# A change to a kernel

A Trainium2 kernel in raw Bass for eight cores. Each change is traced through the code before it is run; then its result is given, and at the end why.

## The inputs

From the reference program:

~~~python
kernel_name = 'mk_xattn_seq_d4_seqx_r4_e7bea6'
~~~

The reference program's inputs, by name, type and shape, before any split over the cores:

~~~text
x: float32 [8, 112, 256]
ctx_1024: float32 [8, 375, 256]
L0_xattn_sa_wq: float32 [256, 256]
L0_xattn_sa_bq: float32 [256]
L0_xattn_sa_wk: float32 [256, 256]
L0_xattn_sa_bk: float32 [256]
L0_xattn_sa_wv: float32 [256, 256]
L0_xattn_sa_bv: float32 [256]
L0_xattn_sa_wo: float32 [256, 256]
L0_xattn_sa_bo: float32 [256]
L0_xattn_ca_wq: float32 [256, 256]
L0_xattn_ca_bq: float32 [256]
L0_xattn_ca_wk: float32 [256, 256]
L0_xattn_ca_bk: float32 [256]
L0_xattn_ca_wv: float32 [256, 256]
L0_xattn_ca_bv: float32 [256]
L0_xattn_ca_wo: float32 [256, 256]
L0_xattn_ca_bo: float32 [256]
L0_xattn_ln1_g: float32 [256]
L0_xattn_ln1_b: float32 [256]
L0_xattn_ln2_g: float32 [256]
L0_xattn_ln2_b: float32 [256]
L0_xattn_ln3_g: float32 [256]
L0_xattn_ln3_b: float32 [256]
L0_xattn_router_w: float32 [256, 8]
L0_xattn_router_b: float32 [8]
L0_xattn_e_w1: float32 [8, 256, 1024]
L0_xattn_e_b1: float32 [8, 1024]
L0_xattn_e_w2: float32 [8, 1024, 256]
L0_xattn_e_b2: float32 [8, 256]
L1_xattn_ln1_g: float32 [256]
L1_xattn_ln1_b: float32 [256]
L1_xattn_ln2_g: float32 [256]
L1_xattn_ln2_b: float32 [256]
L1_xattn_ln3_g: float32 [256]
L1_xattn_ln3_b: float32 [256]
L1_xattn_a1_wq: float32 [256, 256]
L1_xattn_a1_wk: float32 [256, 256]
L1_xattn_a1_wv: float32 [256, 256]
L1_xattn_a1_wo: float32 [256, 256]
L1_xattn_a1_bo: float32 [256]
L1_xattn_a2_wq: float32 [256, 256]
L1_xattn_a2_wk: float32 [256, 256]
L1_xattn_a2_wv: float32 [256, 256]
L1_xattn_a2_wo: float32 [256, 256]
L1_xattn_a2_bo: float32 [256]
L1_xattn_ff_w1: float32 [256, 2048]
L1_xattn_ff_b1: float32 [2048]
L1_xattn_ff_w2: float32 [1024, 256]
L1_xattn_ff_b2: float32 [256]
L1_xattn_d_q1: float32 [1]
L1_xattn_d_k1: float32 [1]
L1_xattn_d_v1: float32 [1]
L1_xattn_d_w1: float32 [1]
L1_xattn_d_q2: float32 [1]
L1_xattn_d_k2: float32 [1]
L1_xattn_d_v2: float32 [1]
L1_xattn_d_w2: float32 [1]
L2_xattn_ln_g: float32 [256]
L2_xattn_ln_b: float32 [256]
L2_xattn_wq: float32 [256, 1024]
L2_xattn_bq: float32 [1024]
L2_xattn_wkv: float32 [256, 2048]
L2_xattn_bkv: float32 [2048]
L2_xattn_wo: float32 [1024, 256]
L2_xattn_bo: float32 [256]
L3_xattn_ln1_g: float32 [256]
L3_xattn_ln1_b: float32 [256]
L3_xattn_attn_qkv_w: float32 [768, 256]
L3_xattn_attn_qkv_b: float32 [768]
L3_xattn_attn_proj_w: float32 [256, 256]
L3_xattn_attn_proj_b: float32 [256]
L3_xattn_ln2_g: float32 [256]
L3_xattn_ln2_b: float32 [256]
L3_xattn_q_w: float32 [256, 256]
L3_xattn_q_b: float32 [256]
L3_xattn_k_w: float32 [256, 256]
L3_xattn_k_b: float32 [256]
L3_xattn_v_w: float32 [256, 256]
L3_xattn_v_b: float32 [256]
L3_xattn_ca_proj_w: float32 [256, 256]
L3_xattn_ca_proj_b: float32 [256]
L3_xattn_ln3_g: float32 [256]
L3_xattn_ln3_b: float32 [256]
L3_xattn_fc_w: float32 [1024, 256]
L3_xattn_fc_b: float32 [1024]
L3_xattn_proj_w: float32 [256, 1024]
L3_xattn_proj_b: float32 [256]
~~~

## The kernel

This version passes the check below. Parts that the changes do not touch are left out, as marked.

~~~python
from contextlib import ExitStack
import concourse.bass as bass
from concourse import mybir
F32 = mybir.dt.float32
BF16 = mybir.dt.bfloat16
F16 = mybir.dt.float16
U32 = mybir.dt.uint32
ALU = mybir.AluOpType
ACT = mybir.ActivationFunctionType
AX = mybir.AxisListType
NCORES = 8
T, D, M = 112, 256, 375
H = 16
HD, HD2 = D // H, 64
HT = 8
KT = D // 128
C, MC = 3, M // 3
E, FF = 8, 1024
FT = FF // 128
NG, GM = 2, FT // 2
MAGIC = 1.5 * 2.0 ** 23
EPS = 1e-5
NRING = 4
NP = 5
NT = 3
SLOTS = 4
HOME = [0, 1, 2, 3, "ff", "attn", 0, 1]
SLOT = KT * FF + FT * D
COLS = {}
# ... lines 30 to 44 left out
NCOL = sum(n for _, n in COLS.values())
ROWS = {name: i for i, name in enumerate([
# ... lines 47 to 49 left out
NROW = len(ROWS)
WEIGHTS = {
# ... lines 52 to 62 left out
    def __init__(self, name, kind, pre=None, res=None, quant=None, causal=False, cross=False, replace=False, **w):
        self.name, self.kind, self.pre, self.res = name, kind, pre, res
        self.quant, self.causal, self.cross, self.replace, self.w = quant, causal, cross, replace, w
        self.wide = kind == "wide"
        self.hd = HD2 if self.wide else HD
        self.per = 1 if cross else 4
        self.slots = H // self.per
        self.keys = M if cross else T
        self.chunk, self.chunks = (MC, C) if cross else (T, 1)
        self.halves = 2
# ... lines 73 to 78 left out
ROUTE = Layer("route", "route", pre=("L0_xattn_ln2_g", "L0_xattn_ln2_b"), replace=True)
L0LN = Layer("L0ln", "norm", pre=("L0_xattn_ln3_g", "L0_xattn_ln3_b"))
# ... lines 81 to 93 left out
L3CA = Layer("L3ca", "attn", pre=("L3_xattn_ln2_g", "L3_xattn_ln2_b"), res="L3_xattn_ca_proj_b", cross=True,
             q=("L3_xattn_q_w", 0), k=("L3_xattn_k_w", 0), v=("L3_xattn_v_w", 0), o=("L3_xattn_ca_proj_w", 0),
             bq=("L3_xattn_q_b", 0), bk=("L3_xattn_k_b", 0), bv=("L3_xattn_v_b", 0))
L3FF = Layer("L3ff", "gelu", pre=("L3_xattn_ln3_g", "L3_xattn_ln3_b"), res="L3_xattn_proj_b",
             w1=("L3_xattn_fc_w", 0), w2=("L3_xattn_proj_w", 0), b1=("L3_xattn_fc_b", 0))
LAYERS = [L0SA, L0CA, ROUTE, L0LN, L1A1, L1A2, L1FF, L2AT, L3SA, L3CA, L3FF]
BEFORE = {L.name: LAYERS[i - 1] for i, L in enumerate(LAYERS) if i}
SELF_ORDER = {
    "plain": "k0 q0 k1 s0 mx0 q1 s1 mx1 ex0 ex1 v s2 mx2 ve tp0 s3 mx3 rs0 te0 ex2 | tp1 av0 te1 ex3 | tp2 av1 te2 fin0 rs1 |"
             " tp3 av2 te3 tro0 | av3 |",
    "wide": "q0 q1 s0 mx0 q2 s1 mx1 ex0 q3 ex1 s2 mx2 tp0 s3 mx3 rs0 te0 ex2 | tp1 av0 te1 ex3 | tp2 av1 te2 fin0 rs1 |"
            " tp3 av2 te3 tro0 | av3 wh |",
    "quant": "k0 q0 v s0 mx0 s1 mx1 ve ex0 k1 q1 rc0 ex1 s2 mx2 sp0 rc1 s3 mx3 tp0 ex2 sp1 te0 | ex3 rc2 tp1 av0 sp2 te1 |"
             " rc3 tp2 av1 sp3 te2 fin0 | tp3 av2 te3 tro0 | av3 |",
}
def attention_steps(L, gap=(), after=(), fill=()):
    fill = list(fill)
# ... lines 111 to 131 left out
    else:
        for part in SELF_ORDER["wide" if L.wide else "quant" if L.quant else "plain"].split("|"):
            for word in part.split():
                kind = word.rstrip("0123456789")
                out.append((kind, L) + ((int(word[len(kind):]),) if len(kind) < len(word) else ()))
            out += fill.pop(0) if fill else []
    return out + [x for f in fill for x in f] + [("fin", L, 1), ("tro", L, 1)] + ([] if L.cross or L.wide else [("wh", L)]) + [("wo", L)]
def hidden_steps(L, gap=(), after=(), fill=()):
    fill = list(fill)
    out = [("ln", L)] + list(gap) + [("trx", L, 0), ("trx", L, 1), ("xb", L)] + list(after)
    for m in range(FT + 2):
        if m < FT:
            out += [("fg", L, m), ("fa", L, m)] if L.kind == "geglu" else [("fa", L, m)]
        if m >= 2:
            out.append(("f2", L, m - 2))
        if fill:
            out += fill.pop(0)
    return out + [("fx", L)]
def expert_steps(fill):
    out, groups = [], [(e, g) for e in range(E) for g in range(NG)]
    for i in range(len(groups) + 1):
# ... lines 153 to 163 left out
def context(L):
    keys = [[("kc", L, mt), ("kce", L, mt)] for mt in range(KT)]
    values = [[("vc", L, c), ("vce", L, c)] for c in range(C)]
    return keys, values
# ... lines 168 to 190 left out
RING = {"trx", "ctr", "q", "k", "v", "kc", "vc", "k2", "v2", "s", "tro", "wo", "fg", "fa", "eh", "bt", "rt1", "rt2", "rt3"}
EMPTIED_BY = {"v": "ve", "kc": "kce", "vc": "vce", "k2": "k2e", "v2": "v2e", "s": "ex"}
class Plan:
    def __init__(self):
        self.steps = network_steps()
        self.ring = self.order(lambda k, L: k in RING)
        self.slot = self.order(lambda k, L: k == "s")
        self.norm = self.order(lambda k, L: k in ("ln", "cl"))
        self.normed = self.order(lambda k, L: k == "ln")
        self.xb = self.order(lambda k, L: k == "xb")
        self.part = self.order(lambda k, L: k == "v2e" or k in ("ve", "kce", "vce") and not L.quant or k == "q" and L.cross and not L.quant)
        self.int = self.order(lambda k, L: k in ("q", "k", "ve", "kce", "vce") and bool(L.quant))
        self.raw_mask = self.order(lambda k, L: k == "k" and bool(L.quant))
        self.masked_q = self.order(lambda k, L: k == "qm")
        self.summed = self.order(lambda k, L: k == "rc")
        self.quant_max = self.order(lambda k, L: k == "mx" and bool(L.quant))
# ... lines 207 to 209 left out
                by = ("dve", "act") if not st[1].cross else ("act",)
                for eng in by:
                    counts[eng] += 1
                self.scaled[st[1].name, st[2]] = {eng: counts[eng] for eng in by}
        self.tp_act = self.order(lambda k, L: k == "te" and not L.quant)
        self.fin = self.order(lambda k, L: k == "fin")
        self.inverse = self.order(lambda k, L: k == "rs")
        self.y = self.order(lambda k, L: k in ("ew", "fx"))
        self.gate = self.order(lambda k, L: k == "fg")
    def order(self, wanted):
        out = {}
        for st in self.steps:
            if wanted(st[0], st[1]):
                out[self.key(st)] = len(out)
        return out
    @staticmethod
    def key(st):
        return (st[0], st[1].name if st[1] else "moe") + st[2:]
D_NAMES = ["L1_xattn_d_q1", "L1_xattn_d_k1", "L1_xattn_d_v1", "L1_xattn_d_w1",
           "L1_xattn_d_q2", "L1_xattn_d_k2", "L1_xattn_d_v2", "L1_xattn_d_w2"]
def network(nc, t, out):
    plan = Plan()
    steps, key_of = plan.steps, plan.key
    with ExitStack() as ctx:
        def sb(name, shape, dt=F32):
            return ctx.enter_context(nc.sbuf_tensor(name, shape, dt))
        def sem(name):
            return ctx.enter_context(nc.semaphore(name))
        def bank(name, dt=F32):
            return ctx.enter_context(nc.psum_tensor(name, [128, 512 if dt == F32 else 1024], dt))
        ident, ident16, identh = sb("ident", [128, 128]), sb("ident16", [128, 128], BF16), sb("identh", [128, 128], F16)
# ... lines 241 to 251 left out
        def col(name, i=0, n=1):
            return cols[:, COLS[name][0] + i:COLS[name][0] + i + n]
        def row(name):
            return rows[:, ROWS[name], :]
# ... lines 256 to 262 left out
        def span(buf, at, k, n):
            return buf[:, at:at + k * n].rearrange("p (k n) -> p k n", k=k)
# ... lines 265 to 277 left out
        LATE = [(2, L1_ATTN), (3, ["L2_xattn_wkv"]), ("ff", ["L1_xattn_ff_w1", "L1_xattn_ff_w2"]),
# ... lines 279 to 284 left out
                k, n = WEIGHTS[name][0] // 128, WEIGHTS[name][1]
                weight[name] = span(buf, at, k, n)
                at += k * n
        w_in = {name: sem("in_" + name) for name in weight}
        expert_in = [sem(f"expert_in{e}") for e in range(E)]
        x, xb, xn = sb("x", [T, D]), sb("xb", [T, D]), sb("xn", [T, D])
        hT = sb("hT", [128, KT, T])
        cT, ctok, cnT = sb("cT", [128, KT, M]), sb("ctok", [T, D]), sb("cnT", [128, KT, T])
        stats, mv, nrm = sb("stats", [T, 2, 6]), sb("mv", [T, 2, 2]), sb("nrm", [T, 2, 2])
        qT = sb("qT", [128, 8, T])
        qS = sb("q_split", [128, KT, 2, T], F16)
        qI = sb("q_int", [128, KT, T], BF16)
        raw = sb("raw", [128, 2, M])
# ... lines 298 to 307 left out
        P = sb("P", [128, NP, 4 * T])
        w2_low = sb("w2_low", [128, FT * D], F16)
        PT = sb("P_turned", [128, NT, 2 * 4 * T + 16], F16)
        PTI = PT[:].bitcast(BF16)
# ... lines 312 to 314 left out
        OT = sb("OT", [128, 8, T])
        hid = sb("hid", [128, 2, FT, T])
# ... lines 317 to 329 left out
        ring = [bank(f"ring{i}") for i in range(NRING)]
        TP = [bank(f"turned{i}") for i in range(2)]
        O = [bank(f"attn_out{i}") for i in range(2)]
        Y = O
        s = {n: sem(n) for n in [
            "ident_in", "cols_in", "half_in", "x_in", "ctx_in", "ctok_in", "rows_in", "route_in", "tables_done", "rows_done", "pad_done",
            "ring_full", "xb_done", "pool_chain", "dve_chain", "act_chain", "stat_done", "rstd_done", "xn_done", "ctok_normed",
            "part_done", "clipped", "int_done", "int_act", "q_masked", "max_done", "rq_done", "rc_done", "whole_max", "scaled_dve",
            "scaled_act", "tp_done", "tp_hi", "turned", "av_done",
            "inverse_done", "fin_done", "y_full", "y_free", "hid_split", "w2_high", "w2_split", "b1_high", "b1_split", "gate_full", "rt_max", "rt_exp", "rt_gap", "rt_w", "comb_done", "stored"]}
        ring_free = [sem(f"ring_free{i}") for i in range(NRING)]
        def ring_bank(key):
            return ring[plan.ring[key] % NRING]
        def ring_mark(key):
            return ring_free[plan.ring[key] % NRING]
        def wait_full(eng, key):
            eng.wait_ge(s["ring_full"], plan.ring[key] + 1)
        def wait_emptied(eng, key):
            u = plan.ring[key]
            eng.wait_ge(ring_free[u % NRING], u // NRING + 1)
        def wait_bank(eng, key):
            u = plan.ring[key]
            if u >= NRING:
                eng.wait_ge(ring_free[u % NRING], u // NRING)
        def wait_x(eng, L):
            if L is L0SA:
                eng.wait_ge(s["x_in"], 16)
            elif L is L0LN:
                eng.wait_ge(s["y_free"], plan.y["ew", "moe", E - 1] + 1)
            else:
                B = BEFORE[L.name]
                if B is L0LN:
                    eng.wait_ge(s["xn_done"], plan.normed["ln", B.name] + 1)
                elif "o" in B.w:
                    wait_emptied(eng, ("wo", B.name))
                else:
                    eng.wait_ge(s["y_free"], plan.y["fx", B.name] + 1)
        def wait_hT(eng, L, kind="trx"):
            for kt in range(KT):
                wait_emptied(eng, (kind, L.name, kt))
        def wait_weight(eng, w):
            eng.wait_ge(w_in[w[0]], 16)
        def wait_turned(eng, j):
            eng.wait_ge(s["turned"], j + 1)
        def wait_scaled(eng, L, n):
            for by, count in plan.scaled[L.name, n].items():
                eng.wait_ge(s["scaled_" + by], count)
        def wtile(w, kt, c0, n):
            return weight[w[0]][:, kt, w[1] + c0:w[1] + c0 + n]
        def parity(L):
            return LAYERS.index(L) % 2
        by_slot = {j: k for k, j in plan.slot.items()}
        def slot_before(j, back):
            return by_slot[j - back]
        layer_of = {L.name: L for L in LAYERS}
        def inv_delta(L, which):
            i = 4 * (L.quant - 1) + "qkvw".index(which)
            return dinv[:, i:i + 1]
        def raw_slot(key):
            return plan.int[key] % 2
        def wait_raw(eng, key):
            eng.wait_ge(s["int_done"], plan.int[key] - 1)
            done = sum(before[0] == "k" and v < plan.int[key] - 1 for before, v in plan.int.items())
            if done:
                eng.wait_ge(s["int_act"], done)
        def quant_source(st):
            kind, L = st[0], st[1]
            ringkey = ({"ve": "v", "kce": "kc", "vce": "vc"}.get(kind, kind), L.name) + st[2:]
            p, n = {"q": (128, T), "k": (128, T), "ve": (T, D), "kce": (128, M), "vce": (MC, D)}[kind]
            return ringkey, p, n, kind[0]
        def scores_in(L, n):
            return L.per * L.keys
        def load(sp, name):
            sp.dma_start(weight[name], t[name].rearrange("(k p) n -> p k n", p=128)).then_inc(w_in[name], 16)
        def load_expert(sp, e):
            for name, place in zip(("L0_xattn_e_w1", "L0_xattn_e_w2"), expert[e]):
                sp.dma_start(place, t[name][e].rearrange("(k p) n -> p k n", p=128)).then_inc(expert_in[e], 16)
        with nc.Block() as block:
            @block.sync
            def _(sp):
# ... lines 410 to 426 left out
                load(sp, "L0_xattn_router_w")
                sp.dma_start(ctok[:], t["ctx_1024"][0:T, :]).then_inc(s["ctok_in"], 16)
                sp.dma_start(iota[:], t["iota"]).then_inc(s["route_in"], 16)
                sp.dma_start(rb_row[:], t["L0_xattn_router_b"].rearrange("(o e) -> o e", o=1).to_broadcast([T, E])
# ... lines 431 to 436 left out
                for name in ("L3_xattn_k_w", "L3_xattn_v_w"):
                    load(sp, name)
                wait_full(sp, ("wo", "L0ca"))
                load_expert(sp, HOME.index("attn"))
                for e in range(SLOTS + 2, E):
                    sp.wait_ge(s["y_full"], plan.y["ew", "moe", HOME.index(HOME[e])] + 1)
                    load_expert(sp, e)
                for place, names in LATE:
                    last_use = E - 1 - HOME[::-1].index(place)
                    sp.wait_ge(s["y_full"], plan.y["ew", "moe", last_use] + 1)
                    for name in names:
                        load(sp, name)
                sp.wait_ge(s["y_free"], plan.y["fx", "L3ff"] + 1)
                sp.dma_start(out, x[:]).then_inc(s["stored"], 16)
                sp.wait_ge(s["stored"], 16)
            @block.tensor
            def _(pe):
                pe.wait_ge(s["ident_in"], 16)
                for st in steps:
                    kind, L, a, key = st[0], st[1], st[2:], key_of(st)
# ... lines 457 to 459 left out
                    if kind in ("trx", "ctr"):
                        src = ctok if kind == "ctr" else xn if L.pre else x
                        if kind == "ctr":
                            pe.wait_ge(s["ctok_normed"], 1)
                        elif L.pre:
                            pe.wait_ge(s["xn_done"], plan.normed["ln", L.name] + 1)
                        else:
                            wait_x(pe, L)
                        kt, = a
                        pe.transpose(to[:, 0:T], src[:, kt * 128:(kt + 1) * 128], ident[0:T, 0:T]).then_inc(s["ring_full"], 1)
                    elif kind in ("q", "k", "k2", "fg", "fa"):
                        m, = a
                        src = cnT if kind == "k2" else hT
                        w = L.w["w1" if kind[0] == "f" else kind[0]]
                        c0 = m * 128 + (FF if kind == "fg" else 0)
                        wait_weight(pe, w)
                        for i in range(2 if kind == "q" and L.wide else 1):
                            c = c0 + (m + i) * 128 if kind == "q" and L.wide else c0
                            for kt in range(KT):
                                wait_emptied(pe, ("ctr" if kind == "k2" else "trx", L.name, kt))
                                last = pe.matmul(to[:, i * T:(i + 1) * T], wtile(w, kt, c, 128), src[:, kt, :], start=kt == 0, stop=kt == KT - 1)
                        last.then_inc(s["ring_full"], 1)
                    elif kind in ("v", "v2"):
                        src, c0, n = (cnT, a[0] * D, D) if kind == "v2" else (hT, 0, D)
                        wait_weight(pe, L.w["v"])
                        for kt in range(KT):
                            wait_emptied(pe, ("ctr" if kind == "v2" else "trx", L.name, kt))
                            last = pe.matmul(to[0:T, 0:n], src[:, kt, :], wtile(L.w["v"], kt, c0, n),
                                             start=kt == 0, stop=kt == KT - 1)
                        last.then_inc(s["ring_full"], 1)
                    elif kind == "kc":
                        pe.wait_ge(s["ctx_in"], 16)
# ... lines 492 to 597 left out
                    elif kind == "tro":
                        half, = a
                        nk = 4 if L.wide else 1
                        pe.wait_ge(s["fin_done"], plan.fin["fin", L.name, half] + 1)
                        for i in range(nk):
                            last = pe.transpose(to[:, i * T:(i + 1) * T], Osb[:, half, i * 128:(i + 1) * 128], ident[0:T, 0:T])
                        last.then_inc(s["ring_full"], 1)
                    elif kind in ("wh", "wo"):
                        nk = 8 if L.wide else KT
                        key = ("wo", L.name)
                        half, to = int(kind == "wo"), ring_bank(key)
                        if kind == "wh":
                            wait_bank(pe, key)
                            wait_weight(pe, L.w["o"])
                        wait_emptied(pe, ("tro", L.name, half))
                        for kt in range(half * nk // 2, (half + 1) * nk // 2):
                            last = pe.matmul(to[0:T, 0:D], OT[:, kt, :], wtile(L.w["o"], kt, 0, D), start=kt == 0, stop=kt == nk - 1)
                        if half:
                            last.then_inc(s["ring_full"], 1)
                    elif kind == "f2":
                        m, = a
                        wait_emptied(pe, ("fa", L.name, m))
                        wait_weight(pe, L.w["w2"])
                        last = pe.matmul(Y[0][0:T, 0:D], hid[:, 0, m, :], wtile(L.w["w2"], m, 0, D), start=m == 0, stop=m == FT - 1)
                        if m == FT - 1:
                            last.then_inc(s["y_full"], 1)
                    elif kind == "eh":
                        e, g = a
                        at = e * FT + g * GM
                        pe.wait_ge(s["b1_split"], 1)
                        pe.matmul(to[:, 0:GM * T].rearrange("p (m n) -> p m n", m=GM), b1_parts[:],
                                  tile_rows[:, at:at + GM].unsqueeze(2).to_broadcast([128, GM, T]), start=True, stop=False)
                        pe.wait_ge(expert_in[e], 32)
                        wait_hT(pe, ROUTE)
                        for i in range(GM):
                            m = g * GM + i
                            for kt in range(KT):
                                last = pe.matmul(to[:, i * T:(i + 1) * T], expert[e][0][:, kt, m * 128:(m + 1) * 128],
                                                 hT[:, kt, :], start=False, stop=i == GM - 1 and kt == KT - 1)
                        last.then_inc(s["ring_full"], 1)
                    elif kind == "ey":
                        e, g = a
                        pe.wait_ge(s["hid_split"], e * NG + g + 1)
                        if g == 0 and e >= 2:
                            pe.wait_ge(s["y_free"], plan.y["ew", "moe", e - 2] + 1)
                        pe.wait_ge(s["w2_split"], e * NG + g + 1)
                        for m in range(g * GM, (g + 1) * GM):
# ... lines 645 to 652 left out
                    elif kind == "rt1":
                        wait_hT(pe, L)
                        wait_weight(pe, ("L0_xattn_router_w", 0))
                        for kt in range(KT):
                            last = pe.matmul(to[0:T, 0:E], hT[:, kt, :], router_w[:, kt, :], start=kt == 0, stop=kt == KT - 1)
                        last.then_inc(s["ring_full"], 1)
                    elif kind == "rt2":
                        pe.wait_ge(s["comb_done"], 1)
                        pe.transpose(to[0:E, 0:T], comb[:], ident[0:T, 0:T]).then_inc(s["ring_full"], 1)
                    elif kind == "rt3":
                        wait_emptied(pe, ("rt2", L.name))
                        pe.wait_ge(s["route_in"], 80)
                        pe.matmul(to[0:T, 0:D], cbT, eb2[:], start=True, stop=True).then_inc(s["ring_full"], 1)
            @block.scalar
            def _(act):
                act.wait_ge(s["pad_done"], 1)
                act.activation(touched[:], neghalf[:], ACT.Exp)
                for st in steps:
                    kind, L, a, key = st[0], st[1], st[2:], key_of(st)
                    if kind in RING and kind not in EMPTIED_BY:
                        frm = ring_bank(key)
                    if kind == "cols":
                        act.wait_ge(s["cols_in"], 16)
                    elif kind == "tables":
                        act.wait_ge(s["tables_done"], 1)
                    elif kind in ("ve", "kce", "vce") and L.quant:
                        ringkey, p, n, which = quant_source(st)
                        i = raw_slot(key)
                        wait_full(act, ringkey)
                        if plan.int[key] >= 2:
                            wait_raw(act, key)
                        act.activation(raw[0:p, i, 0:n], ring_bank(ringkey)[0:p, 0:n], ACT.Copy, bias=MAGIC,
                                       scale=inv_delta(L, which)[0:p]).then_inc(ring_mark(ringkey), 1)
                    elif kind == "k" and L.quant:
                        mt, = a
# ... lines 688 to 794 left out
                    elif kind == "rt2":
                        wait_full(act, key)
                        act.activation(cbT, frm[0:E, 0:T], ACT.Copy).then_inc(ring_mark(key), 1)
            @block.gpsimd
            def _(pool):
                chain = [0]
                def link(ins):
                    chain[0] += 1
                    ins.then_inc(s["pool_chain"], 1)
                    pool.wait_ge(s["pool_chain"], chain[0])
                pool.wait_ge(s["rows_in"], 16)
                link(pool.tensor_tensor(row("L0_xattn_ln1_b"), row("L0_xattn_ln1_b"), row("L0_xattn_ca_bo"), ALU.add))
                pool.wait_ge(s["pad_done"], 1)
                for st in steps:
                    kind, L, a, key = st[0], st[1], st[2:], key_of(st)
                    if kind == "cols":
                        pool.wait_ge(s["cols_in"], 16)
                    elif kind == "tables":
                        pool.wait_ge(s["tables_done"], 1)
                    elif kind == "xb" and L.replace:
                        pool.wait_ge(s["xn_done"], plan.normed["ln", L.name] + 1)
                        link(pool.tensor_tensor(xb[:], xn[:], row(L.pre[0]), ALU.mult))
                        pool.tensor_tensor(xb[:], xb[:], row(L.pre[1]), ALU.add).then_inc(s["xb_done"], 1)
                    elif kind == "xb":
                        if L.pre:
                            pool.wait_ge(s["xn_done"], plan.normed["ln", L.name] + 1)
                        else:
                            wait_x(pool, L)
                        pool.tensor_tensor(xb[:], x[:], row(L.res), ALU.add).then_inc(s["xb_done"], 1)
                    elif kind in ("ln", "cl"):
                        i = plan.norm[key]
                        pool.wait_ge(s["stat_done"], i + 1)
                        slot = kind == "cl"
                        pool.tensor_tensor(nrm[:, slot, 1:2], nrm[:, slot, 0:1], neghalf[0:T, :], ALU.pow).then_inc(s["rstd_done"], 1)
                    elif kind == "mx" and L.quant:
                        n, = a
                        j = plan.slot["s", L.name, n]
                        pool.wait_ge(s["whole_max"], plan.quant_max[key] + 1)
                        if j >= 4:
                            wait_emptied(pool, slot_before(j, 4))
                        pool.tensor_scalar(negm[:, j % 4, 0:L.per], negmax[:, j % 4, 0:L.per],
                                           dmul[0:T, 2 * (L.quant - 1):2 * L.quant - 1], None, ALU.mult).then_inc(s["max_done"], 1)
                    elif kind == "rc":
                        n, = a
                        j = plan.slot["s", L.name, n]
                        pool.wait_ge(s["rc_done"], plan.summed[key] + 1)
                        if plan.summed[key] >= 4:
                            before = slot_before(j, 4)
                            wait_scaled(pool, layer_of[before[1]], before[2])
                        pool.tensor_scalar(rq[:, j % 4, 0:L.per], rsum[:, j % 4, 0:L.per], inv_delta(L, "w")[0:T], None, ALU.mult
                                           ).then_inc(s["rq_done"], 1)
            @block.vector
            def _(dve):
                chain = [0]
                def link(ins):
                    chain[0] += 1
                    ins.then_inc(s["dve_chain"], 1)
                    dve.wait_ge(s["dve_chain"], chain[0])
                dve.memset(neghalf[:], -0.5)
                dve.memset(PT[:], 0.0).then_inc(s["pad_done"], 1)
                for st in steps:
# ... lines 856 to 860 left out
                    elif kind == "tables":
# ... lines 862 to 867 left out
                        at = COLS[L2AT.w["bk"][0]][0] + L2AT.w["bk"][1]
                        dve.tensor_tensor(wide_bias[:], cols[:, at:at + 8].unsqueeze(2).to_broadcast([128, 8, 2]),
                                          wide_masks.unsqueeze(1).to_broadcast([128, 8, 2]), ALU.mult)
                        dve.tensor_scalar(magic_masked[:], masks, -MAGIC, None, ALU.mult).then_inc(s["tables_done"], 1)
                    elif kind in ("ln", "cl"):
                        i, slot = plan.norm[key], kind == "cl"
                        src, dst = (ctok, ctok) if slot else (x, xn)
                        if slot:
                            dve.wait_ge(s["ctok_in"], 16)
                        else:
                            wait_x(dve, L)
                        link(dve.bn_stats(stats[:, slot, :], src[:]))
                        link(dve.bn_aggr(mv[:, slot, :], stats[:, slot, :]))
                        r = nrm[:, slot, :]
                        dve.tensor_scalar(r[:, 0:1], mv[:, slot, 1:2], EPS, None, ALU.add).then_inc(s["stat_done"], 1)
                        if slot:
                            continue
                        if L is L0LN:
                            dve.wait_ge(s["rows_in"], 16)
                            link(dve.scalar_tensor_tensor(xn[:], src[:], mv[:, slot, 0:1], row(L.pre[0]), ALU.subtract, ALU.mult))
                        dve.wait_ge(s["rstd_done"], i + 1)
                        if L is L0LN:
                            dve.scalar_tensor_tensor(x[:], xn[:], r[:, 1:2], row(L.pre[1]), ALU.mult, ALU.add).then_inc(s["xn_done"], 1)
                        else:
                            dve.tensor_scalar(dst[:], src[:], mv[:, slot, 0:1], r[:, 1:2], ALU.subtract, ALU.mult
                                              ).then_inc(s["xn_done"], 1)
                    elif kind == "cln":
                        i = plan.norm["cl", L.name]
                        dve.wait_ge(s["rstd_done"], i + 1)
                        dve.tensor_scalar(ctok[:], ctok[:], mv[:, 1, 0:1], nrm[:, 1, 1:2], ALU.subtract, ALU.mult
                                          ).then_inc(s["ctok_normed"], 1)
                    elif kind in ("trx", "ctr"):
                        kt, = a
                        wait_full(dve, key)
                        dst = (cnT if kind == "ctr" else hT)[:, kt, :]
                        if L.pre:
                            ins = dve.tensor_scalar(dst, frm[:, 0:T], col(L.pre[0], kt), col(L.pre[1], kt), ALU.mult, ALU.add)
                        else:
                            ins = dve.tensor_copy(dst, frm[:, 0:T])
                        ins.then_inc(ring_mark(key), 1)
                    elif kind in ("q", "k", "ve", "kce", "vce") and L.quant:
                        ringkey, p, n, which = quant_source(st)
                        r = raw[0:p, raw_slot(key), 0:n]
                        if kind in ("q", "k"):
# ... lines 912 to 914 left out
                            dve.tensor_scalar(r, ring_bank(ringkey)[0:p, 0:n], inv_delta(L, which)[0:p], MAGIC, ALU.mult, ALU.add
                                              ).then_inc(ring_mark(ringkey), 1)
                        wait_emptied(dve, ringkey)
                        dve.tensor_scalar(r, r, MAGIC - 128.0, MAGIC + 127.0, ALU.max, ALU.min).then_inc(s["clipped"], 1)
# ... lines 919 to 1034 left out
                    elif kind == "fin":
# ... lines 1036 to 1045 left out
                        else:
                            dve.wait_ge(s["inverse_done"], plan.inverse["rs", L.name, half] + 1)
                            dve.wait_ge(s["av_done"], last_slot + 1)
                            ins = dve.tensor_tensor(Osb[:, half, 0:w].rearrange("p (h d) -> p h d", h=nh),
                                                    src.rearrange("p (h d) -> p h d", h=nh),
                                                    rout[:, hs].unsqueeze(2).to_broadcast([T, nh, L.hd]), ALU.mult)
                        ins.then_inc(s["fin_done"], 1)
                    elif kind == "tro":
                        half, = a
# ... lines 1055 to 1061 left out
                                ins = dve.tensor_scalar(OT[:, half, :], frm[:, 0:T], bias, None, ALU.add)
                            else:
                                ins = dve.tensor_tensor(dst, src, bias.unsqueeze(2).to_broadcast([128, nk, T]), ALU.add)
                        else:
                            ins = dve.tensor_copy(dst, src)
                        ins.then_inc(ring_mark(key), 1)
                    elif kind == "wo":
                        wait_full(dve, key)
                        dve.wait_ge(s["xb_done"], plan.xb["xb", L.name] + 1)
                        dve.tensor_tensor(x[:], frm[0:T, 0:D], xb[:], ALU.add).then_inc(ring_mark(key), 1)
                    elif kind == "fx":
                        dve.wait_ge(s["y_full"], plan.y[key] + 1)
                        dve.wait_ge(s["xb_done"], plan.xb["xb", L.name] + 1)
                        dve.tensor_tensor(x[:], Y[0][0:T, 0:D], xb[:], ALU.add).then_inc(s["y_free"], 1)
                    elif kind == "fa" and L.kind == "geglu":
                        m, = a
                        wait_full(dve, key)
                        wait_emptied(dve, ("fg", L.name, m))
                        dve.scalar_tensor_tensor(hid[:, 0, m, :], frm[:, 0:T], col(L.w["b1"][0], m), gate[:, m % 2, :],
                                                 ALU.add, ALU.mult).then_inc(ring_mark(key), 1)
                    elif kind == "ws":
                        e, g = a
                        ms = slice(g * GM, (g + 1) * GM)
                        dve.wait_ge(s["w2_high"], e * NG + g + 1)
                        dve.tensor_tensor(w2_halves[e % 2][1][:, ms, :], expert[e][1][:, ms, :], w2_halves[e % 2][0][:, ms, :],
                                         ALU.subtract).then_inc(s["w2_split"], 1)
                    elif kind == "bt":
                        dve.wait_ge(s["b1_high"], 1)
                        dve.wait_ge(s["half_in"], 16 * 3)
                        dve.tensor_tensor(b1_parts[64:128, :], frm[64:128, 0:128], b1_parts[64:128, :], ALU.subtract
                                          ).then_inc(ring_mark(key), 1)
                        dve.tensor_tensor(tile_rows[:], identh[:, 0:64], identh[:, 64:128], ALU.add).then_inc(s["b1_split"], 1)
                    elif kind == "eh":
                        e, g = a
# ... lines 1096 to 1139 left out
_NAMES = ["L0_xattn_e_w1", "L0_xattn_e_w2", "L0_xattn_e_b2", "L0_xattn_router_b"]
def kernel(**inputs):
# ... lines 1142 to 1153 left out
    arrays["causal16"] = _np.tile(_np.where(_np.tri(T) > 0, 0.0, -1e30), (1, 4)).astype(bf16)
    arrays["iota"] = _np.tile(_np.arange(E, dtype=_np.float32), (T, 1))
    masks = (_np.arange(128)[:, None] // HD == _np.arange(HT)).astype(_np.float32)
    wide = (_np.arange(128)[:, None] // HD2 == _np.arange(2)).astype(_np.float32)
# ... lines 1158 to 1172 left out
    for name, a in list(arrays.items()) + list(per_core.items()):
# ... lines 1174 to 1177 left out
        aps[name] = nc.dram_tensor(f"in_{name}_dram", one.shape, mybir.dt.from_np(one.dtype), kind="ExternalInput").ap()
    out = nc.dram_tensor("out_dram", (T, D), F32, kind="ExternalOutput").ap()
# ... lines 1180 to 1183 left out
~~~

## The check

Each version is built for the chip and then run in the instruction-level simulator with its race detector on. The run must end, and the outputs must be finite and agree with the reference within bounds. A version can fail by a data race, a semaphore race, a deadlock, NaN or inf, wrong values, a read of memory that it has not written, or a refusal by the build. The simulator fills memory that was never written with NaN and refuses most reads of bytes that still belong to an earlier tile.

## Change 1, to the kernel above

~~~diff
--- before.py
+++ after.py
@@ -97,6 +97,7 @@
 L3FF = Layer("L3ff", "gelu", pre=("L3_xattn_ln3_g", "L3_xattn_ln3_b"), res="L3_xattn_proj_b",
              w1=("L3_xattn_fc_w", 0), w2=("L3_xattn_proj_w", 0), b1=("L3_xattn_fc_b", 0))
 LAYERS = [L0SA, L0CA, ROUTE, L0LN, L1A1, L1A2, L1FF, L2AT, L3SA, L3CA, L3FF]
+REPLACED = [LAYERS[i - 1] for i, L in enumerate(LAYERS) if L.replace]
 BEFORE = {L.name: LAYERS[i - 1] for i, L in enumerate(LAYERS) if i}
 SELF_ORDER = {
     "plain": "k0 q0 k1 s0 mx0 q1 s1 mx1 ex0 ex1 v s2 mx2 ve tp0 s3 mx3 rs0 te0 ex2 | tp1 av0 te1 ex3 | tp2 av1 te2 fin0 rs1 |"
@@ -135,11 +136,14 @@
                 kind = word.rstrip("0123456789")
                 out.append((kind, L) + ((int(word[len(kind):]),) if len(kind) < len(word) else ()))
             out += fill.pop(0) if fill else []
-    return out + [x for f in fill for x in f] + [("fin", L, 1), ("tro", L, 1)] + ([] if L.cross or L.wide else [("wh", L)]) + [("wo", L)]
+    out += [x for f in fill for x in f] + [("rx", L)] + ([] if L.cross or L.wide else [("wh", L)])
+    return out + [("fin", L, 1), ("tro", L, 1), ("wo", L)]
 def hidden_steps(L, gap=(), after=(), fill=()):
     fill = list(fill)
     out = [("ln", L)] + list(gap) + [("trx", L, 0), ("trx", L, 1), ("xb", L)] + list(after)
     for m in range(FT + 2):
+        if m == 2:
+            out.append(("rx", L))
         if m < FT:
             out += [("fg", L, m), ("fa", L, m)] if L.kind == "geglu" else [("fa", L, m)]
         if m >= 2:
@@ -197,6 +201,7 @@
         self.slot = self.order(lambda k, L: k == "s")
         self.norm = self.order(lambda k, L: k in ("ln", "cl"))
         self.normed = self.order(lambda k, L: k == "ln")
+        self.whole = self.order(lambda k, L: k == "xb" and L.replace)
         self.xb = self.order(lambda k, L: k == "xb")
         self.part = self.order(lambda k, L: k == "v2e" or k in ("ve", "kce", "vce") and not L.quant or k == "q" and L.cross and not L.quant)
         self.int = self.order(lambda k, L: k in ("q", "k", "ve", "kce", "vce") and bool(L.quant))
@@ -213,6 +218,7 @@
                 self.scaled[st[1].name, st[2]] = {eng: counts[eng] for eng in by}
         self.tp_act = self.order(lambda k, L: k == "te" and not L.quant)
         self.fin = self.order(lambda k, L: k == "fin")
+        self.copied = self.order(lambda k, L: k in ("wo", "fx") and L not in REPLACED)
         self.inverse = self.order(lambda k, L: k == "rs")
         self.y = self.order(lambda k, L: k in ("ew", "fx"))
         self.gate = self.order(lambda k, L: k == "fg")
@@ -288,6 +294,7 @@
         w_in = {name: sem("in_" + name) for name in weight}
         expert_in = [sem(f"expert_in{e}") for e in range(E)]
         x, xb, xn = sb("x", [T, D]), sb("xb", [T, D]), sb("xn", [T, D])
+        diag = sb("diag", [T, T])
         hT = sb("hT", [128, KT, T])
         cT, ctok, cnT = sb("cT", [128, KT, M]), sb("ctok", [T, D]), sb("cnT", [128, KT, T])
         stats, mv, nrm = sb("stats", [T, 2, 6]), sb("mv", [T, 2, 2]), sb("nrm", [T, 2, 2])
@@ -333,7 +340,7 @@
         Y = O
         s = {n: sem(n) for n in [
             "ident_in", "cols_in", "half_in", "x_in", "ctx_in", "ctok_in", "rows_in", "route_in", "tables_done", "rows_done", "pad_done",
-            "ring_full", "xb_done", "pool_chain", "dve_chain", "act_chain", "stat_done", "rstd_done", "xn_done", "ctok_normed",
+            "ring_full", "xb_done", "pool_chain", "dve_chain", "act_chain", "stat_done", "x_copied", "rstd_done", "xn_done", "xn_whole", "ctok_normed",
             "part_done", "clipped", "int_done", "int_act", "q_masked", "max_done", "rq_done", "rc_done", "whole_max", "scaled_dve",
             "scaled_act", "tp_done", "tp_hi", "turned", "av_done",
             "inverse_done", "fin_done", "y_full", "y_free", "hid_split", "w2_high", "w2_split", "b1_high", "b1_split", "gate_full", "rt_max", "rt_exp", "rt_gap", "rt_w", "comb_done", "stored"]}
@@ -352,18 +359,29 @@
             if u >= NRING:
                 eng.wait_ge(ring_free[u % NRING], u // NRING)
         def wait_x(eng, L):
+            B = BEFORE.get(L.name)
             if L is L0SA:
                 eng.wait_ge(s["x_in"], 16)
             elif L is L0LN:
                 eng.wait_ge(s["y_free"], plan.y["ew", "moe", E - 1] + 1)
+            elif B is L0LN:
+                eng.wait_ge(s["xn_done"], plan.normed["ln", B.name] + 1)
+            elif "o" in B.w:
+                wait_full(eng, ("wo", B.name))
             else:
-                B = BEFORE[L.name]
-                if B is L0LN:
-                    eng.wait_ge(s["xn_done"], plan.normed["ln", B.name] + 1)
-                elif "o" in B.w:
-                    wait_emptied(eng, ("wo", B.name))
-                else:
-                    eng.wait_ge(s["y_free"], plan.y["fx", B.name] + 1)
+                eng.wait_ge(s["y_full"], plan.y["fx", B.name] + 1)
+        def x_of(L):
+            B = BEFORE.get(L.name)
+            if B in (None, ROUTE, L0LN):
+                return x[:]
+            return (ring_bank(("wo", B.name)) if "o" in B.w else Y[0])[0:T, 0:D]
+        def wait_copied(eng, B):
+            eng.wait_ge(s["x_copied"], plan.copied["wo" if "o" in B.w else "fx", B.name] + 1)
+        def x_mark(L):
+            B = BEFORE[L.name]
+            if B in (ROUTE, L0LN):
+                return None
+            return ring_mark(("wo", B.name)) if "o" in B.w else s["y_free"]
         def wait_hT(eng, L, kind="trx"):
             for kt in range(KT):
                 wait_emptied(eng, (kind, L.name, kt))
@@ -447,6 +465,7 @@
                     for name in names:
                         load(sp, name)
                 sp.wait_ge(s["y_free"], plan.y["fx", "L3ff"] + 1)
+                wait_copied(sp, L3FF)
                 sp.dma_start(out, x[:]).then_inc(s["stored"], 16)
                 sp.wait_ge(s["stored"], 16)
             @block.tensor
@@ -466,7 +485,21 @@
                         else:
                             wait_x(pe, L)
                         kt, = a
-                        pe.transpose(to[:, 0:T], src[:, kt * 128:(kt + 1) * 128], ident[0:T, 0:T]).then_inc(s["ring_full"], 1)
+                        if kind == "trx" and L.pre:
+                            pe.matmul(to[:, 0:T], xn[:, kt * 128:(kt + 1) * 128], diag[:], start=True, stop=True
+                                      ).then_inc(s["ring_full"], 1)
+                        else:
+                            pe.transpose(to[:, 0:T], src[:, kt * 128:(kt + 1) * 128], ident[0:T, 0:T]).then_inc(s["ring_full"], 1)
+                    elif kind == "rx":
+                        pe.wait_ge(s["xb_done"], plan.xb["xb", L.name] + 1)
+                        if "o" in L.w:
+                            key = ("wo", L.name)
+                            opens = not (L.cross or L.wide)
+                            if opens:
+                                wait_bank(pe, key)
+                            pe.matmul(ring_bank(key)[0:T, 0:D], ident[0:T, 0:T], xb[:], start=opens, stop=False)
+                        else:
+                            pe.matmul(Y[0][0:T, 0:D], ident[0:T, 0:T], xb[:], start=True, stop=False)
                     elif kind in ("q", "k", "k2", "fg", "fa"):
                         m, = a
                         src = cnT if kind == "k2" else hT
@@ -611,14 +644,15 @@
                             wait_weight(pe, L.w["o"])
                         wait_emptied(pe, ("tro", L.name, half))
                         for kt in range(half * nk // 2, (half + 1) * nk // 2):
-                            last = pe.matmul(to[0:T, 0:D], OT[:, kt, :], wtile(L.w["o"], kt, 0, D), start=kt == 0, stop=kt == nk - 1)
+                            last = pe.matmul(to[0:T, 0:D], OT[:, kt, :], wtile(L.w["o"], kt, 0, D),
+                                             start=kt == 0 and (L.cross or L.wide), stop=kt == nk - 1)
                         if half:
                             last.then_inc(s["ring_full"], 1)
                     elif kind == "f2":
                         m, = a
                         wait_emptied(pe, ("fa", L.name, m))
                         wait_weight(pe, L.w["w2"])
-                        last = pe.matmul(Y[0][0:T, 0:D], hid[:, 0, m, :], wtile(L.w["w2"], m, 0, D), start=m == 0, stop=m == FT - 1)
+                        last = pe.matmul(Y[0][0:T, 0:D], hid[:, 0, m, :], wtile(L.w["w2"], m, 0, D), start=False, stop=m == FT - 1)
                         if m == FT - 1:
                             last.then_inc(s["y_full"], 1)
                     elif kind == "eh":
@@ -675,6 +709,17 @@
                         act.wait_ge(s["cols_in"], 16)
                     elif kind == "tables":
                         act.wait_ge(s["tables_done"], 1)
+                    elif kind == "trx" and L.pre and a[0] == 1:
+                        wait_full(act, key)
+                        act.activation(hT[:, 1, :], frm[:, 0:T], ACT.Identity, bias=col(L.pre[1], 1), scale=col(L.pre[0], 1)
+                                       ).then_inc(ring_mark(key), 1)
+                    elif kind == "wo" and L not in REPLACED:
+                        wait_full(act, key)
+                        act.activation(x[:], frm[0:T, 0:D], ACT.Copy).then_inc(s["x_copied"], 1)
+                    elif kind == "fx":
+                        act.wait_ge(s["y_full"], plan.y[key] + 1)
+                        cs = slice(D // 2, D) if L is L3FF else slice(0, D)
+                        act.activation(x[:, cs], Y[0][0:T, cs], ACT.Copy).then_inc(s["x_copied"], 1)
                     elif kind in ("ve", "kce", "vce") and L.quant:
                         ringkey, p, n, which = quant_source(st)
                         i = raw_slot(key)
@@ -812,12 +857,14 @@
                     elif kind == "tables":
                         pool.wait_ge(s["tables_done"], 1)
                     elif kind == "xb" and L.replace:
-                        pool.wait_ge(s["xn_done"], plan.normed["ln", L.name] + 1)
-                        link(pool.tensor_tensor(xb[:], xn[:], row(L.pre[0]), ALU.mult))
+                        pool.wait_ge(s["xn_whole"], plan.whole["xb", L.name] + 1)
+                        link(pool.tensor_tensor(xb[:], xb[:], row(L.pre[0]), ALU.mult))
                         pool.tensor_tensor(xb[:], xb[:], row(L.pre[1]), ALU.add).then_inc(s["xb_done"], 1)
                     elif kind == "xb":
                         if L.pre:
                             pool.wait_ge(s["xn_done"], plan.normed["ln", L.name] + 1)
+                            if x_mark(L):
+                                wait_copied(pool, BEFORE[L.name])
                         else:
                             wait_x(pool, L)
                         pool.tensor_tensor(xb[:], x[:], row(L.res), ALU.add).then_inc(s["xb_done"], 1)
@@ -871,26 +918,31 @@
                         dve.tensor_scalar(magic_masked[:], masks, -MAGIC, None, ALU.mult).then_inc(s["tables_done"], 1)
                     elif kind in ("ln", "cl"):
                         i, slot = plan.norm[key], kind == "cl"
-                        src, dst = (ctok, ctok) if slot else (x, xn)
                         if slot:
                             dve.wait_ge(s["ctok_in"], 16)
+                            src = ctok[:]
                         else:
                             wait_x(dve, L)
-                        link(dve.bn_stats(stats[:, slot, :], src[:]))
+                            src = x_of(L)
+                        link(dve.bn_stats(stats[:, slot, :], src))
                         link(dve.bn_aggr(mv[:, slot, :], stats[:, slot, :]))
-                        r = nrm[:, slot, :]
-                        dve.tensor_scalar(r[:, 0:1], mv[:, slot, 1:2], EPS, None, ALU.add).then_inc(s["stat_done"], 1)
+                        dve.tensor_scalar(nrm[:, slot, 0:1], mv[:, slot, 1:2], EPS, None, ALU.add).then_inc(s["stat_done"], 1)
                         if slot:
                             continue
+                        mean, rstd = mv[:, 0, 0:1], nrm[:, 0, 1:2]
                         if L is L0LN:
                             dve.wait_ge(s["rows_in"], 16)
-                            link(dve.scalar_tensor_tensor(xn[:], src[:], mv[:, slot, 0:1], row(L.pre[0]), ALU.subtract, ALU.mult))
+                            link(dve.scalar_tensor_tensor(xn[:], src, mean, row(L.pre[0]), ALU.subtract, ALU.mult))
+                            dve.wait_ge(s["rstd_done"], i + 1)
+                            dve.scalar_tensor_tensor(x[:], xn[:], rstd, row(L.pre[1]), ALU.mult, ALU.add).then_inc(s["xn_done"], 1)
+                            continue
+                        if x_mark(L) and BEFORE[L.name] not in REPLACED:
+                            wait_copied(dve, BEFORE[L.name])
+                        ins = dve.tensor_scalar(xn[:], src, mean, None, ALU.subtract)
+                        if x_mark(L):
+                            ins.then_inc(x_mark(L), 1)
                         dve.wait_ge(s["rstd_done"], i + 1)
-                        if L is L0LN:
-                            dve.scalar_tensor_tensor(x[:], xn[:], r[:, 1:2], row(L.pre[1]), ALU.mult, ALU.add).then_inc(s["xn_done"], 1)
-                        else:
-                            dve.tensor_scalar(dst[:], src[:], mv[:, slot, 0:1], r[:, 1:2], ALU.subtract, ALU.mult
-                                              ).then_inc(s["xn_done"], 1)
+                        dve.tensor_scalar(diag[:], ident[0:T, 0:T], rstd, None, ALU.mult).then_inc(s["xn_done"], 1)
                     elif kind == "cln":
                         i = plan.norm["cl", L.name]
                         dve.wait_ge(s["rstd_done"], i + 1)
@@ -898,6 +950,8 @@
                                           ).then_inc(s["ctok_normed"], 1)
                     elif kind in ("trx", "ctr"):
                         kt, = a
+                        if kind == "trx" and L.pre and kt == 1:
+                            continue
                         wait_full(dve, key)
                         dst = (cnT if kind == "ctr" else hT)[:, kt, :]
                         if L.pre:
@@ -1065,14 +1119,11 @@
                         else:
                             ins = dve.tensor_copy(dst, src)
                         ins.then_inc(ring_mark(key), 1)
-                    elif kind == "wo":
-                        wait_full(dve, key)
-                        dve.wait_ge(s["xb_done"], plan.xb["xb", L.name] + 1)
-                        dve.tensor_tensor(x[:], frm[0:T, 0:D], xb[:], ALU.add).then_inc(ring_mark(key), 1)
-                    elif kind == "fx":
+                    elif kind == "xb" and L.replace:
+                        dve.tensor_scalar(xb[:], xn[:], nrm[:, 0, 1:2], None, ALU.mult).then_inc(s["xn_whole"], 1)
+                    elif kind == "fx" and L is L3FF:
                         dve.wait_ge(s["y_full"], plan.y[key] + 1)
-                        dve.wait_ge(s["xb_done"], plan.xb["xb", L.name] + 1)
-                        dve.tensor_tensor(x[:], Y[0][0:T, 0:D], xb[:], ALU.add).then_inc(s["y_free"], 1)
+                        dve.tensor_copy(x[:, 0:D // 2], Y[0][0:T, 0:D // 2]).then_inc(s["y_free"], 1)
                     elif kind == "fa" and L.kind == "geglu":
                         m, = a
                         wait_full(dve, key)
~~~

### Trace

1. Hunks in order.
   - `REPLACED` lists the layers that precede a `replace` layer.
   - `attention_steps` adds `rx` and puts `wh` before `fin 1` and `tro 1`. `hidden_steps` adds `rx` at m == 2.
   - `Plan` gains `whole` and `copied`.
   - Buffer `diag` is [T, T], and the new semaphores are `x_copied` and `xn_whole`.
   - `wait_x` waits for the matmul instead of the evacuation. `x_of`, `wait_copied` and `x_mark` are new.
   - The sync queue gets `wait_copied`.
   - PE: `trx` becomes a matmul with `diag`, `rx` adds `xb` into the `wo` bank or Y[0], and the `wo` and `f2` start flags change.
   - ACT: hT[:, 1] and the copies into x.
   - Pool: the `xb` waits change.
   - DVE: `ln` reads PSUM, `trx 1` is skipped, `xb` is prepared for replace layers, the `wo` add is gone, and `fx` remains only for L3FF.

2. Start flags for attention. Plain and quant layers now run `rx`, `wh`, `tro 1`, `wo`. `rx` waits `wait_bank`, then writes with start=True. `wh` handles kt 0 with `start=kt == 0 and (L.cross or L.wide)`, which is False. `wo` handles kt 1 with stop=True. The sum is xb + both products. Wide: `wh` is inside `SELF_ORDER` (`av3 wh`), opens with start=True, then `rx` adds with start=False, then kt 4..7. Cross: its `wh` lies in omitted lines. `wo` alone covers only kt 1, and the shared return excludes `wh` for cross, so an earlier `wh` must be in `out`. All regions are [0:T, 0:D], and no other group is open in the bank. `tro 1` uses another ring bank, since its ring number is one less.

3. Can `rx` deadlock by waiting for the bank earlier? With `wo` at number u, `tro 1` is u-1, and the bank needs u-4 emptied. That is a user older than `tro 1`, whose emptying step precedes `rx` in the list. No cycle forms.

4. FF. At m == 2 the list holds `rx`, then `fa 2`, then `f2 0`. `rx` opens Y[0] with start=True, and all eight `f2` use start=False, with stop at m 7. Y[0] is O[0]: could a `fin` of the attention layer before still read it? `rx` waits `xb_done`, Pool waited `xn_done`, and `ln` waited for `wo`, which came after both `fin` steps. It is ordered.

5. Normalised transpose. `pe.matmul(to[:, 0:T], xn[:, kt...], diag[:])` has lhsT [112, 128], rhs [112, 112] and out [128, 112]. It gives xn.T times rstd, with xn = x - mean. For the layers with this transpose only the `diag` write increments `xn_done`; is xn complete then? The Trainium skill, VectorE page, says the next DVE op, if it is held, starts only after the pipe empties. That page warns that same-engine reads are not covered, but this reader is PE, waiting on the later instruction's completion. `diag` itself reads ident and rstd, after `rstd_done`, and not xn.

6. DVE reads xn itself in `tensor_scalar(xb[:], xn[:], nrm...)`, with no link. In the order ln, trx 0, xb, DVE first waits ring_full of `trx 0`, whose PE matmul waited `xn_done`, so the read is ordered. For ROUTE and replace attention layers that order is in omitted lines. The visible `hidden_steps` has it.

7. Who copies x? ACT copies at `wo` unless L is in `REPLACED`, and at every `fx`. `Plan.copied` counts the same set, so index + 1 matches the increments. L0CA precedes ROUTE, whose xb comes from xn, so no copy is needed. If L0CA is also a replace layer (Pool adds `ca_bo` into `ln1_b`, which suggests so), L0SA is skipped likewise. L0LN reads x written by `ew` and waits `y_free`. Its `continue` comes before `x_mark`.

8. `x_mark` uses `BEFORE[L.name]`, and L0SA has no entry. It is called for layers with `pre`. L0SA's definition is left out. The post-norm shape of layer 0 (ROUTE and L0LN carry ln2 and ln3, and ln1 joins ca_bo) leaves no norm for L0SA, so neither Pool nor `ln` calls it. Similarly a later layer without `pre` would read x before the copy under the new `wait_x`. The printed L3 layers all carry `pre`. The others are not visible.

9. Release of the bank. The `wo` bank is freed by the next `ln`'s `tensor_scalar(xn, src, mean)`, after `wait_copied` where ACT also reads. Trip L1A1 to L1A2: PE fills, ACT copies x, DVE runs bn_stats, waits for `x_copied`, computes xn and increments ring_free. PE cannot overwrite early. Y[0] after L1FF: L2AT's `ln` increments `y_free` under the same wait, and its `av` follows `trx` on PE, which needs `xn_done`. `plan.y` stays in order: L1FF's increment comes from L2AT, L3FF's from DVE's `fx`.

10. WAR on x: ACT overwrites x after ring_full of `wo`. Pool's read of x gave `xb_done`, which `rx` awaited before `wo`. DVE's read of x in L1A1's `ln` precedes `xn_done`, awaited by Pool. Both are closed. WAR on xb: PE's `rx` read completes in order before `wo`, and the next writer (Pool or DVE) starts after that layer's `ln`. Behind a `wo`, the next diag and xn writes come after the same ring_full.

11. hT[:, 1] on ACT: `frm` is set because trx is in RING and not in EMPTIED_BY. DVE skips exactly `trx`, L.pre, kt 1, so each ring use has one increment. bias and scale are [128, 1] SBUF columns, legal for ACTIVATE, after the `cols` wait. `bn_stats` and `tensor_scalar` take one PSUM input each. `Copy` with an SBUF output is legal.

12. Two readers of one bank: ACT `Copy` and DVE `bn_stats` both start on ring_full, and at L3FF ACT and DVE read halves of Y[0] after `y_full`. The Trainium skill, PSUM page, says ACT and DVE reads on one bank × quadrant collide on the chip. Nothing orders these. The bytes are only read, so no value depends on the order in an instruction-level model. A detector that counts read against read would give B. This stays a real risk.

13. The end: sync waits `y_free` for DVE's half and `x_copied` for ACT's half, then stores x. Both halves of 128 columns are covered. `diag` costs 448 bytes per partition, and there are two more semaphores. The total cannot be formed, and the growth is small.

14. Forecast: no certain fault follows from the printed lines. The riskiest new access is the early reuse of the `wo` bank while ACT copies x, closed by `wait_copied(dve, BEFORE[L.name])` before the increment of `x_mark(L)`. The leading possible fault is the unordered pair of PSUM reads in step 12, then the unseen layer definitions of step 8. A pass is expected.

Verdict before the run: it passes the check (chance of passing: 75 in 100).

### Result

The version failed with a data race.

~~~text
PsumBankConflict: PSUM bank conflict (core 0): Activation READ(ring2) and the earlier DVE READ(ring2) both use PSUM bank 2, partitions 0-31, and nothing orders them: the earlier instruction is DVE instruction #238 and engine Activation is only synchronized with DVE instructions through #237.
Prior Instruction I-3823 : DVE BNStats wait:S[ring_full]>=87 out=[dt.float32@stats_set:[[12, 112], [1, 6]]] in=[dt.float32@ring2_set:[[512, 112], [1, 256]]]  update:S[dve_chain]++1
Current Instruction I-2782 : ACT Activation wait:S[ring_full]>=87 out=[dt.float32@x_set:[[256, 112], [1, 256]]] in=[dt.float32@ring2_set:[[512, 112], [1, 256]], 0, 1, 0] func=ActivationFunctionType.Copy  update:S[x_copied]++1
~~~

## Trying a fix

Step 12 names this fault. Instruction I-3823, DVE `bn_stats`, and I-2782, ACT `Copy`, each wait only for `ring_full>=87` and read ring2; ACT is synchronised with DVE only through #237, not #238. The same slip stands at the `ln` behind `fx` and in the two L3FF halves. DVE must wait for `x_copied` before its first read.

~~~diff
--- before.py
+++ after.py
@@ -924,4 +924,6 @@
                         else:
                             wait_x(dve, L)
+                            if x_mark(L) and BEFORE[L.name] not in REPLACED:
+                                wait_copied(dve, BEFORE[L.name])
                             src = x_of(L)
                         link(dve.bn_stats(stats[:, slot, :], src))
@@ -937,6 +939,4 @@
                             dve.scalar_tensor_tensor(x[:], xn[:], rstd, row(L.pre[1]), ALU.mult, ALU.add).then_inc(s["xn_done"], 1)
                             continue
-                        if x_mark(L) and BEFORE[L.name] not in REPLACED:
-                            wait_copied(dve, BEFORE[L.name])
                         ins = dve.tensor_scalar(xn[:], src, mean, None, ALU.subtract)
                         if x_mark(L):
@@ -1124,4 +1124,5 @@
                     elif kind == "fx" and L is L3FF:
                         dve.wait_ge(s["y_full"], plan.y[key] + 1)
+                        wait_copied(dve, L3FF)
                         dve.tensor_copy(x[:, 0:D // 2], Y[0][0:T, 0:D // 2]).then_inc(s["y_free"], 1)
                     elif kind == "fa" and L.kind == "geglu":
~~~

Every DVE read of a bank that ACT copies now follows `x_copied`, and a bank read at an `ln` is still released by the later `xn` write. ACT's copy needs only the matmul's count and stands before the next `ln` in the step list, so no cycle forms. No count or buffer changes. L0LN gets None from `x_mark` and skips the wait. What remains is a fault in left-out lines, or one later than this message. Chance of passing: 85 in 100.

The patched version passed the check.

The run confirms that ordering ACT's copy before DVE's reads removes the conflict; the patched version was not run on a chip. The patch cures the fault and keeps the change's split of work, but `bn_stats`, and at L3FF DVE's half, no longer run beside ACT's copy. No run tested the L3FF hunk alone. That ACT's copy stands before the next `ln` in the step list is likely only, since `network_steps` is left out.

## Why change 1 failed

The deciding rule is that two engines may not use one PSUM bank and quadrant with nothing ordering them, reads included. Both the run's message and the Trainium skill's PSUM page state it. Before the change DVE alone emptied the `wo` bank and Y[0] into x with its `tensor_tensor`, and the next `bn_stats` read x in SBUF.

A chip would be harmed where the reads overlap. The skill's campaign measured ScalarE-read with VectorE-read raising `PSUM_COLLISION`, mostly with wrong data, on disjoint columns too. This kernel on a chip: not run.

The trace in hindsight. Step 12 reached the fault and then waived it: "The bytes are only read, so no value depends on the order in an instruction-level model." It left open whether the detector counts read against read and still let the pair pass, although the PSUM page cited in that very step counts reads against reads. Step 14 named the pair "the leading possible fault", yet it also said "no certain fault follows from the printed lines" and expected a pass. The missing order is certain from printed lines, so it should have decided the verdict instead of being called "a real risk".

Step 9 ordered only `tensor_scalar(xn, src, mean)` against ACT and passed over `bn_stats` as a reader needing order.

Step 5 leaned on the DRAIN for xn's completion, though the VectorE page says DRAIN is no data-visibility fence; the pass does not settle that for a chip.

The L3FF halves, also named in step 12, are the same kind of conflict. The first run stopped earlier, so that pair was not shown to fail; the patched version orders it by `x_copied`.

To carry over. When a change gives a PSUM bank a second engine, check every access by one engine, reads included, against every access by the other in the same 32-partition quadrant, and require that semaphores order the two. A shared wait on the producing matmul orders neither, and disjoint columns do not help.
